# A change to a kernel

A Trainium2 kernel in raw Bass. Each change is traced through the code before it is run; then its result is given, and at the end why.

## The inputs

From the reference program:

~~~python
kernel_name = 'mk_xattn_ffn_d1_seqx_r4_51f25f'
~~~

The reference program's inputs, by name, type and shape:

~~~text
x: float32 [4, 512, 512]
itok_BxS_13_99985: int32 [4, 512]
ctx_2048: float32 [4, 512, 512]
L0_ffn_router_w: float32 [8, 512]
L0_ffn_wg: float32 [8, 512, 512]
L0_ffn_wu: float32 [8, 512, 512]
L0_ffn_wd: float32 [8, 512, 512]
~~~

## The kernel

This version passes the check below. Parts that the changes do not touch are left out, as marked.

~~~python
from contextlib import ExitStack
import concourse.bass as bass
from concourse import mybir
ALU = mybir.AluOpType
ACT = mybir.ActivationFunctionType
X = mybir.AxisListType.X
F32 = mybir.dt.float32
F32R = mybir.dt.float32r
BF16 = mybir.dt.bfloat16
F16 = mybir.dt.float16
I16 = mybir.dt.int16
I32 = mybir.dt.int32
U32 = mybir.dt.uint32
P = 128
N = 2048
D = 512
K = D // P
TILES = N // P
E1, E2 = 4, 8
B1 = TILES + E1 - 1
B2 = TILES + E2 - 1
# ... lines 22 to 24 left out
QMAX = 127.0
CAP = N + P
FILLER_BLOCK = E2 * CAP
SCRATCH_ROWS = FILLER_BLOCK + P
# ... lines 29 to 34 stand in the diff
DVE_COLS = 512
# ... lines 36 to 48 stand in the diff
EXTRA_CUTS = (0, 704, 1376, 2048)
SCALE_PIECES = len(EXTRA_CUTS) - 1
FIRST_PIECE = (3, 11)
EXTRA_SUMS = {FIRST_PIECE[i] + j: (i, j) for i in range(2) for j in range(SUM_PIECES)}
# ... lines 53 to 56 left out
def moe_program(nc, x_in, tokens_in, ctx_in, router_in, weights_in, out):
    with ExitStack() as whole:
        stack = [whole]
        def sb(name, shape, dt):
            return stack[-1].enter_context(nc.sbuf_tensor(name, shape, dt))
        def sem(name):
            return whole.enter_context(nc.semaphore(name))
        x1_rows = nc.dram_tensor("x1_rows", [SCRATCH_ROWS, ROW], F32).ap()
        bank = [whole.enter_context(nc.psum_tensor(f"bank{i}", [P, D], F32)) for i in range(8)]
# ... lines 66 to 72 left out
        row = [sb(f"row{i}", [P, ROW], F32) for i in range(ROWS)]
        squares = sb("squares", [P, D], F32)
        x1T = sb("x1T", [P, D], F32)
        filler = sb("filler", [P, ROW], F32)
        ident = sb("ident", [P, P], F32)
        ident16 = sb("ident16", [P, P], BF16)
        before = sb("before", [P, P], F32)
# ... lines 80 to 85 left out
        iota = sb("iota", [P, P], F32)
# ... lines 87 to 89 left out
        token1 = sb("token1", [P, TILES], F32)
# ... lines 91 to 119 left out
        ln2 = [sb(f"ln2_{i}", [P, 5], F32) for i in range(2)]
# ... lines 121 to 126 left out
        ebase16 = sb("ebase16", [P, E2], BF16)
        early_full = sb("early_full", [P, E2], I32)
        expert_block = sb("expert_block", [P, E2], F32)
# ... lines 130 to 133 left out
        late_first = sb("late_first", [P, RUNS], F32)
        early_reached, late_reached = sb("early_reached", [P, E2 + 2], F32), sb("late_reached", [P, RUNS + 2], F32)
        early_delta, late_delta = sb("early_delta", [P, E2 + 2], F32), sb("late_delta", [P, RUNS + 2], F32)
        expert_step = sb("expert_step", [P, RUNS], F32)
        in_run = [sb(f"in_run{i}", [P, RUNS], F32) for i in range(2)]
        picked = [sb(f"picked{i}", [P, RUNS + 2], F32) for i in range(2)]
# ... lines 140 to 150 stand in the diff
        fac = [sb(f"fac{i}", [P, 3], F32) for i in range(2)]
        with ExitStack() as inner:
            stack.append(inner)
            h = sb("h", [P, D], F32)
# ... lines 155 to 180 left out
        def cols_of(slots, col, n=1):
            if slots[0] < EARLY:
                tile, first = staged[slots[0] // 3], slots[0] % 3
            else:
                tile, first = late_rows, slots[0] - EARLY
            if len(slots) == 1:
                return tile[:, first * ROW + col:first * ROW + col + n]
            three = tile[:, first * ROW:(first + len(slots)) * ROW].rearrange("p (s c) -> p s c", c=ROW)
            return three[:, :, col:col + n]
        hT_ps, pT_ps, x1T_ps, y_ps = bank[0], bank[1], bank[2], bank[3]
        a_ps = [bank[4], bank[5]]
        counts_ps, mean_ps, logits_ps = bank[6][:, 0:E2], bank[6], bank[7]
        tT_ps = bank[0][:, 0:D // 2].bitcast(BF16)
# ... lines 194 to 200 stand in the diff
        iota_read, part_made = sem("iota_read"), sem("part_made")
        consts_ready = sem("consts_ready")
        ctx_in_sem = [sem(f"ctx_in{e}") for e in range(E1)]
        ctx_hi_ready, ctx_lo_ready = sem("ctx_hi_ready"), sem("ctx_lo_ready")
        router_sum_ready, router_mean_ready, centred = (
            sem(n) for n in ("router_sum_ready", "router_mean_ready", "centred"))
        sorting, sort_pe, placing = sem("sorting"), sem("sort_pe"), sem("placing")
        hot_ready, pool_hot_ready = sem("hot_ready"), sem("pool_hot_ready")
        flagged, blocks_hot_ready, pool_hi_ready = sem("flagged"), sem("blocks_hot_ready"), sem("pool_hi_ready")
        table_read, sorted1, experts1_ready, tables1_ready, gathering = (
            sem(n) for n in ("table_read", "sorted1", "experts1_ready", "tables1_ready", "gathering"))
        staged_in = [sem(f"staged_in{i}") for i in range(2)]
        staged_early_in = [sem(f"staged_early_in{i}") for i in range(2)]
        abs_ready, mean_ready, w_mean_ready, w_scale_ready = (
            sem(n) for n in ("abs_ready", "mean_ready", "w_mean_ready", "w_scale_ready"))
        dve_part, act_part, cut_ready = sem("dve_part"), sem("act_part"), sem("cut_ready")
        extra_in, extra_abs_ready, extra_total_ready, extra_mean_ready, extra_scale_ready, extra_part = (
            sem(n) for n in ("extra_in", "extra_abs_ready", "extra_total_ready", "extra_mean_ready", "extra_scale_ready",
                             "extra_part"))
        x_in_sem = [sem(f"x_in{i}") for i in range(RING)]
        stats_ready, moments_ready, var_ready, rstd1_ready = (
            sem(n) for n in ("stats_ready", "moments_ready", "var_ready", "rstd1_ready"))
        h_ready, hT_ready, hT_hi_ready, hT_lo_ready = (sem(n) for n in ("h_ready", "hT_ready", "hT_hi_ready", "hT_lo_ready"))
        a_ready, sil_ready, p_ready = (sem(n) for n in ("a_ready", "sil_ready", "p_ready"))
        pT_ready, pT_hi_ready, pT_lo_ready = (sem(n) for n in ("pT_ready", "pT_hi_ready", "pT_lo_ready"))
        y_ready, x1_ready, mean2_ready, norm2 = (sem(n) for n in ("y_ready", "x1_ready", "mean2_ready", "norm2"))
        squares_ready, largest_ready = sem("squares_ready"), sem("largest_ready")
        x1T_ready, x1T_copied, logits_ready = (sem(n) for n in ("x1T_ready", "x1T_copied", "logits_ready"))
        best_ready, choice_ready, onehot_ready = sem("best_ready"), sem("choice_ready"), sem("onehot_ready")
# ... lines 230 to 240 stand in the diff
            sem(n) for n in ("prod_ready", "amax_ready", "inv_ready", "r_scale_ready", "out_scale_ready"))
        r8_ready, rT_ps_ready, rT_ready = (sem(n) for n in ("r8_ready", "rT_ps_ready", "rT_ready"))
        d_ready, out_ready, out_done = sem("d_ready"), sem("out_ready"), sem("out_done")
        POOL_TILES = 3
        def landed(b):
# ... lines 246 to 251 stand in the diff
            sp.dma_start(token_ids[:, :], tokens_in).then_inc(token_in, 16)
            sp.dma_start(router[:, :], router_in).then_inc(router_landed, 16)
            def load_context(e):
                sp.dma_start(ctx_raw[e], ctx_in[e]).then_inc(ctx_in_sem[e], 16)
            def load_weights(i):
                if i in (2, 3):
                    sp.dma_start(staged_of(i), weights_in[ORDER[i]]).then_inc(staged_early_in[i - 2], 16)
                    return
                if i >= 4:
                    last = i - 4 if i < 6 else i - 2
                    sp.wait_ge(dve_part, last + 1)
                    sp.wait_ge(act_part, last + 1)
                sp.dma_start(staged_of(i), weights_in[ORDER[i]]).then_inc(staged_in[i % 2], 16)
# ... lines 265 to 268 left out
            sp.wait_ge(gathering, 2)
# ... lines 270 to 272 left out
            load_context(3)
            for i in range(4, len(ORDER)):
                load_weights(i)
# ... lines 276 to 281 stand in the diff
                if i == FIRST_PIECE[1] + ABOVE + 1:
                    sp.wait_ge(extra_part, SCALE_PIECES)
                    sp.dma_start(extra, weights_in[EXTRA[1]]).then_inc(extra_in, 16)
            def load(s):
                first = sp.value_load(base[s >= EARLY][s:s + 1, 0:1], min_val=0, max_val=SCRATCH_ROWS - P)
                sp.dma_start(cols_of([s], 0, ROW), x1_rows[bass.ds(first, P)]).then_inc(x1_in[s], 16)
            sp.wait_ge(slots_ready, 1)
            for b in range(EARLY_AFTER - ROWS + 1, EARLY_AFTER + 1):
                sp.wait_ge(row_out[b % ROWS], landed(b))
            for s in range(EARLY):
                if s % 3 == 0:
# ... lines 293 to 315 stand in the diff
            pool.iota(iota_i[:, :], [[1, P]], base=0, channel_multiplier=0).then_inc(made, 1)
            pool.iota(token1_i[:, :], [[P, TILES]], base=1, channel_multiplier=1).then_inc(made, 1)
            pool.memset(ones_wide, 1.0).then_inc(made, 1)
            pool.memset(before[:, :], 0.0).then_inc(made, 1)
            pool.memset(ones[:, :], 1.0).then_inc(made, 1)
            pool.wait_ge(made, 4)
            pool.affine_select(before[:, :], before[:, :], [[-1, P]], ALU.is_ge, 1.0, base=0,
                               channel_multiplier=1).then_inc(made, 1)
            pool.memset(ident[:, :], 0.0).then_inc(made, 1)
            pool.wait_ge(made, 7)
            pool.affine_select(ident[:, :], ident[:, :], [[-1, P]], ALU.not_equal, 1.0, base=0,
                               channel_multiplier=1).then_inc(made, 1)
            pool.memset(half_powers[:, :], -0.5).then_inc(made, 1)
            pool.memset(minus_one[:, :], -1.0).then_inc(made, 1)
            pool.memset(expert_step[:, :], 1.0).then_inc(made, 1)
            pool.memset(filler[:, :], 1.0).then_inc(made, 1)
            pool.wait_ge(made, 11)
            pool.memset(expert_step[:, 0:1], 0.0).then_inc(made, 1)
            pool.memset(expert_step[:, E2:E2 + 1], 1.0 - E2).then_inc(made, 1)
            pool.memset(expert_step[:, 2 * E2:], 0.0).then_inc(made, 1)
            pool.memset(early_first[:, 0:1], 0.0).then_inc(made, 1)
            pool.memset(late_first[:, 0:1], float(EARLY)).then_inc(made, 1)
            for runs, reached, delta in ((E2, early_reached, early_delta), (RUNS, late_reached, late_delta)):
# ... lines 339 to 346 stand in the diff
            pool.wait_ge(iota_read, 1)
            pool.memset(part_of_block, 1.0 / P).then_inc(part_made, 1)
            pool.wait_ge(placing, 1)
            wide = [P, TILES, B1]
# ... lines 351 to 379 left out
            def quantising(b):
                deviation_of(b)
                steps_of(b)
            def deviation_of(b):
                if not 0 <= b < B1:
                    return
                s, r = ln2[b % 2], row[b % ROWS]
                pool.wait_ge(squares_ready, b + 1)
# ... lines 388 to 393 stand in the diff
                pool.wait_ge(norm2, 7 * b + 1)
                pool.wait_ge(largest_ready, b + 1)
                pool.tensor_tensor(r[:, RSTD:INV + 1], s[:, 2:4], half_powers[:, :], ALU.pow).then_inc(norm2, 1)
# ... lines 397 to 404 stand in the diff
                pool.tensor_scalar(r[:, CUBE:CUBE + 1], s[:, 4:5], s[:, 4:5], s[:, 4:5],
                                   ALU.mult, ALU.mult).then_inc(norm2, 1)
            def place(b):
                if not 0 <= b < B1:
                    return
                if b >= ROWS:
                    pool.wait_ge(row_out[b % ROWS], landed(b - ROWS))
# ... lines 412 to 414 left out
            def store(b):
                if not 0 <= b < B1:
                    return
                pool.wait_ge(store_at_ready, b + 1)
                pool.wait_ge(norm2, 7 * b + 7)
                pool.indirect_dma_start(x1_rows, bass.IndirectOffsetOnAxis(ap=store_at[b % ROWS][:, :], axis=0),
                                        row[b % ROWS][:, :], None, bounds_check=SCRATCH_ROWS - 1, oob_is_err=False)\
                    .then_inc(row_out[b % ROWS], 16)
# ... lines 423 to 446 left out
            def factors_of(group):
                slots = list(GROUPS[group])
                few = slice(slots[0], slots[-1] + 1)
                late = slots[0] >= EARLY
                first, n = (EARLY, B2 - EARLY) if late else (0, EARLY)
                gu, gud = (by_slot[late][:, i * n + slots[0] - first:i * n + slots[-1] + 1 - first, None] for i in (0, 1))
# ... lines 453 to 479 stand in the diff
                    output_scale(u - 1)
                if 0 <= u - 4 < B2:
                    scatter(u - 4)
                for group in range(1, len(GROUPS)):
                    if u == GROUPS[group][0] - 1:
                        factors_of(group)
            pool.wait_ge(out_done, 16 * B2)
        @block.scalar
        def _(act):
# ... lines 489 to 536 left out
            def square(b):
# ... lines 538 to 542 left out
                nc.scalar.activation(squares[:, :], row[b % ROWS][:, 0:D], ACT.Square,
                                     bias=row[b % ROWS][:, NEG:NEG + 1],
                                     accum_out=ln2[b % 2][:, 1:2]).then_inc(squares_ready, 1)
# ... lines 546 to 595 left out
            def copy_by_slot(late):
                act.wait_ge(blocks_ready, late + 1)
                nc.scalar.activation(by_slot[late][:, :], by_slot_ps[late], ACT.Copy).then_inc(by_slot_ready, 1)
# ... lines 599 to 647 left out
            relu_square(1)
            quantise_prod(0)
            evict_tT(3)
            for u in range(2, STEPS):
# ... lines 652 to 658 stand in the diff
        @block.vector
        def _(dve):
            chain = sem("chain")
            count = [0]
# ... lines 663 to 666 left out
            dve.wait_ge(made, 2)
# ... lines 668 to 673 left out
            for e in range(1, E1):
                last = dve.tensor_scalar(at_least[:, e * TILES:(e + 1) * TILES], token_ids[:, :],
# ... lines 676 to 682 left out
            dve.wait_ge(made, 3)
            dve.tensor_tensor_scan(scan[:, :], ones_wide, member[:, :], 0.0, ALU.mult, ALU.add)
            link(dve.tensor_reduce(per_expert, m3, X, ALU.add))
            link(dve.tensor_tensor(earlier[:, :], scan[:, :], member[:, :], ALU.subtract))
            dve.sem_inc(sorting, 1)
            dve.wait_ge(router_landed, 16)
            dve.tensor_reduce(router_sum[:, :], router[:, :].rearrange("p (k e) -> p e k", k=K), X,
                              ALU.add).then_inc(router_sum_ready, 1)
# ... lines 691 to 697 stand in the diff
            link(dve.tensor_scalar(blocks, count_ps, 1.0 / P, 0.5 - 0.5 / P, ALU.max, ALU.add))
            link(dve.tensor_tensor(excess, blocks, count_ps, ALU.subtract))
            link(dve.tensor_tensor_scan(excess_sum, ones[:, 0:E1], excess, 0.0, ALU.mult, ALU.add))
            link(dve.tensor_tensor(lift, excess_sum, excess, ALU.subtract))
            wide = [P, E1, TILES]
            rank3 = bank[7][:, 0:E1 * TILES].rearrange("p (e t) -> p e t", e=E1)
# ... lines 704 to 711 left out
            wide = [P, TILES, B1]
            dve.tensor_tensor(block_hot, iota[:, None, 0:B1].to_broadcast(wide),
                              place_block[:, :, None].to_broadcast(wide), ALU.is_equal).then_inc(flagged, 1)
# ... lines 715 to 722 left out
            dve.tensor_scalar(gather1[:, :], table_ps, -1.0, 0.0, ALU.add, ALU.max).then_inc(sorted1, 1)
            wide = [P, B1, E1 - 1]
            started13 = started1[:, :].rearrange("p (b e) -> p b e", b=B1)
            link(dve.tensor_tensor(started13, iota[:, 0:B1, None].to_broadcast(wide),
                                   small[:, 4:5, 1:].to_broadcast(wide), ALU.is_ge))
            link(dve.tensor_reduce(expert1_f[:, :], started13, X, ALU.add))
            dve.tensor_copy(expert1[:, :], expert1_f[:, :]).then_inc(experts1_ready, 1)
            dve.tensor_scalar(pad1[:, :], table_ps, 0.0, BEYOND, ALU.is_equal, ALU.mult).then_inc(tables1_ready, 1)
# ... lines 731 to 737 stand in the diff
            dve.tensor_tensor(router3, router3, router_sum[:, None, :].to_broadcast([P, K, E2]),
                              ALU.subtract).then_inc(centred, 1)
            def low_half(e, part):
                first = part * K * D // 2
                cols = slice(e * K * D + first, e * K * D + first + K * D // 2)
                if part == 0:
                    dve.wait_ge(*((ctx_hi_ready, e + 1) if e < 2 else (pool_hi_ready, e - 1)))
                ins = dve.tensor_tensor(ctx_lo[:, cols], ctx_raw[e][:, first:first + K * D // 2],
# ... lines 746 to 753 left out
            def scale_of(i):
                m = ORDER[i]
                dve.wait_ge(w_mean_ready, i + 1)
                dve.reciprocal(w_scale[:, m:m + 1], w_mean[:, m:m + 1]).then_inc(w_scale_ready, 1)
# ... lines 758 to 771 left out
            def extra_total(x, i):
                dve.wait_ge(extra_abs_ready, SUM_PIECES * (x + 1))
                dve.tensor_reduce(abs_sum[:, 2 * i + 1:2 * i + 2], extra_sum[:, SUM_PIECES * x:SUM_PIECES * (x + 1)],
                                  X, ALU.add).then_inc(extra_total_ready, 1)
# ... lines 776 to 779 left out
            def extra_scale(x):
                m = EXTRA[x]
                dve.wait_ge(extra_mean_ready, x + 1)
                dve.reciprocal(w_scale[:, m:m + 1], w_mean[:, m:m + 1]).then_inc(extra_scale_ready, 1)
# ... lines 784 to 830 left out
            def residual(b):
# ... lines 832 to 834 left out
                if b >= 2:
                    dve.wait_ge(norm2, 7 * (b - 1))
                if b >= ROWS:
                    dve.wait_ge(row_out[b % ROWS], landed(b - ROWS))
                dve.scalar_tensor_tensor(row[b % ROWS][:, 0:D], y_ps[:, :], 1.0, x[b % RING], ALU.mult,
                                         ALU.add, accum_out=ln2[b % 2][:, 0:1]).then_inc(x1_ready, 1)
# ... lines 841 to 846 left out
            def largest(b):
# ... lines 848 to 850 left out
                dve.tensor_scalar(squares[:, :], squares[:, :], 0.0, 1e-37, ALU.max, ALU.max,
                                  accum_out=ln2[b % 2][:, 3:4]).then_inc(largest_ready, 1)
# ... lines 853 to 878 left out
            def next_link(ins):
                count[0] += 1
                ins.then_inc(chain, 1)
            def after_links():
                dve.wait_ge(chain, count[0])
            def slot_tables(late, runs, reached, first, delta):
                one, pick = in_run[late], picked[late]
                after_links()
# ... lines 887 to 904 stand in the diff
                after_links()
                dve.tensor_tensor_reduce(picked[late][:, 0:runs], one[:, 0:runs], gu_mean[:, 0:runs], 1.0, 0.0,
# ... lines 907 to 916 stand in the diff
            def early_slots():
                dve.wait_ge(counted, EARLY_AFTER + 1)
                next_link(dve.tensor_scalar(early_full[:, :], counts_ps, 1.0 / P, 0.5 / P - 0.5, ALU.mult, ALU.add))
                after_links()
                dve.sem_inc(counts_read, 1)
                dve.tensor_tensor(early_delta[:, 1:E2], expert_block[:, 1:], early_full[:, 0:E2 - 1], ALU.subtract)
# ... lines 923 to 932 left out
                next_link(dve.tensor_tensor(taken_full_ends[:, 0:E2], early_left[:, :], early_capped[:, 0:E2],
                                            ALU.subtract))
                yield
                after_links()
                next_link(dve.tensor_scalar(late_delta[:, 0:1], taken_full_ends[:, 0:1], -1.0 - EARLY, None, ALU.add))
                yield
# ... lines 939 to 945 stand in the diff
                after_links()
                dve.sem_inc(counts_read, 1)
                next_link(dve.tensor_tensor_scan(late_first[:, 1:], at[:, E2:], at[:, 0:2 * E2], float(EARLY),
                                                 ALU.add, ALU.subtract))
                dve.tensor_tensor(late_delta[:, 1:2 * E2], at[:, 1:2 * E2], at[:, E2:3 * E2 - 1], ALU.subtract)
                dve.tensor_scalar(late_delta[:, 2 * E2:RUNS], at[:, 3 * E2 - 1:], -1.0, float(FILLER_BLOCK // P),
# ... lines 952 to 955 left out
            def mean_products():
                means = w_mean[:, :].rearrange("p (e k) -> p k e", k=3)
                wide = [P, 2, E2]
                gu, gud = (m[:, 0:2 * E2].rearrange("p (r e) -> p r e", r=2) for m in (gu_mean, gud_mean))
# ... lines 960 to 971 left out
            def quantise(b):
                if not 0 <= b < B2:
                    return
                dve.wait_ge(x1_in[b], 16)
                if b >= 2:
                    dve.wait_ge(tT_ready, b - 1)
                else:
                    dve.wait_ge(hT_ready, B1)
                dve.tensor_scalar(t8[b % 2][:, :], cols_of([b], 0, D), cols_of([b], NEG), cols_of([b], SCALE),
                                  ALU.add, ALU.mult).then_inc(t8_ready, 1)
            def product_of(b):
                if not 0 <= b < B2:
                    return
                dve.wait_ge(u_ready, b + 1)
                dve.wait_ge(relu2_ready, b + 1)
                if b >= 2:
                    dve.wait_ge(r8_ready, b - 1)
                dve.tensor_tensor(prod[b % 2][:, :], u_ps[b % 2][:, :], relu2[:, :], ALU.mult)\
                    .then_inc(prod_ready, 1)
            def largest_product(b):
                if not 0 <= b < B2:
                    return
                dve.wait_ge(prod_ready, b + 1)
                if b >= 2:
                    dve.wait_ge(out_scale_ready, b - 1)
                f = fac[b % 2]
                dve.tensor_reduce(f[:, 0:1], prod[b % 2][:, :], X, ALU.max,
                                  apply_absolute_value=True).then_inc(amax_ready, 1)
            def product_scale(b):
                if not 0 <= b < B2:
                    return
# ... lines 1003 to 1012 stand in the diff
                dve.wait_ge(d_ready, b + 1)
                dve.wait_ge(out_scale_ready, b + 1)
                dve.scalar_tensor_tensor(cols_of([b], 0, D), down_bank(b)[:, :], out_scale[:, b:b + 1],
                                         cols_of([b], 0, D), ALU.mult, ALU.add).then_inc(out_ready, 1)
# ... lines 1017 to 1127 left out
            top_logits(B1 - 1)
            choice(B1 - 1)
            one_hot(B1 - 1)
            quantise(2)
# ... lines 1132 to 1156 stand in the diff
            pe.wait_ge(made, 6)
            pe.wait_ge(sorting, 1)
            width = E1 * TILES
            pe.matmul(bank[7][:, 0:width], before[:, :], member[:, :], start=True, stop=False)
            pe.matmul(bank[7][:, 0:width], ones[:, :], earlier[:, :], start=False, stop=True)
# ... lines 1162 to 1167 left out
            for i in range(TILES - POOL_TILES):
# ... lines 1169 to 1173 left out
                last = pe.matmul(bank[6][:, 0:B1], row_hot[:, POOL_TILES + i, :], block_hot[:, POOL_TILES + i, :],
                                 start=(i == 0), stop=(i == TILES - POOL_TILES - 1))
            last.then_inc(sort_pe, 1)
            pe.wait_ge(table_read, 1)
            pe.wait_ge(consts_ready, 1)
            pe.matmul(counts_ps, ones16[:, :], ebase16[:, :], start=True, stop=True)
            def transpose1(ps, src):
                for k in range(K):
                    last = pe.transpose(ps[:, k * P:(k + 1) * P], src[:, k * P:(k + 1) * P], ident[:, :])
                return last
            def product1(ps, hi, lo, e, b=None):
                pairs = [(hi, ctx_hi), (hi, ctx_lo), (lo, ctx_hi)]
                for n, (left, right) in enumerate(pairs):
# ... lines 1187 to 1192 left out
                    for k in range(K):
                        last = pe.matmul(ps[:, :], left[:, k * P:(k + 1) * P],
# ... lines 1195 to 1247 left out
            def transpose_x1(b):
# ... lines 1249 to 1253 left out
                transpose1(x1T_ps, row[b % ROWS]).then_inc(x1T_ready, 1)
            def logits(b):
# ... lines 1256 to 1260 left out
                for k in range(K):
                    last = pe.matmul(logits_ps[:, 0:E2], x1T[:, k * P:(k + 1) * P],
                                     router[:, k * E2:(k + 1) * E2], start=(k == 0), stop=(k == K - 1))
                last.then_inc(logits_ready, 1)
# ... lines 1265 to 1278 left out
            def transpose2(ps, src):
                for k in range(K):
                    last = pe.transpose(ps[:, k * P:(k + 1) * P], src[:, k * P:(k + 1) * P].bitcast(BF16),
                                        ident16[:, :])
                return last
            def product2(ps, left, e, kind):
                for k in range(K):
                    last = pe.matmul(ps[:, :], left[:, k * P:(k + 1) * P],
# ... lines 1287 to 1290 left out
            def load_ffn_expert(b):
                if not 0 <= b < B2:
                    return
                if b in (0, EARLY):
                    pe.wait_ge(experts2_ready, 1 if b < EARLY else 2)
                ffn_expert[b] = pe.value_load(expert2[b >= EARLY][b:b + 1, 0:1], min_val=0, max_val=E2 - 1)
            def spread_means(late):
                if late:
                    pe.wait_ge(counts_read, 2)
# ... lines 1300 to 1306 stand in the diff
                    return
                pe.wait_ge(t8_ready, b + 1)
                if b >= 1:
                    pe.wait_ge(qT_ready, b)
                else:
                    pe.wait_ge(hT_lo_ready, B1)
                transpose2(tT_ps, t8[b % 2]).then_inc(tT_ready, 1)
            def gate_product(b):
                if not 0 <= b < B2:
                    return
# ... lines 1317 to 1322 left out
                if b == 1:
                    pe.wait_ge(by_slot_ready, 1)
# ... lines 1325 to 1344 left out
            def down_product(b):
                if not 0 <= b < B2:
                    return
                pe.wait_ge(rT_ready, b + 1)
# ... lines 1349 to 1357 stand in the diff
                else:
                    pe.wait_ge(relu_ready, B2 - 1)
                product2(down_bank(b), rT[b % 2], ffn_expert[b], 2).then_inc(d_ready, 1)
            def warm_up(n):
                for _ in range(n):
                    pe.matmul(bank[3][:, :], iota16[:, :], iota16[:, None, :].to_broadcast([P, K, P]),
                              start=True, stop=True)
            sum_mean(0)
# ... lines 1366 to 1417 left out
            load_ffn_expert(3)
            transpose_r(0)
            for u in range(3, B2):
# ... lines 1421 to 1433 stand in the diff
def kernel(x, itok_BxS_13_99985, ctx_2048, L0_ffn_router_w, L0_ffn_wg, L0_ffn_wu, L0_ffn_wd):
    import numpy as np
    import concourse.bacc as bacc
# ... lines 1437 to 1456 left out
~~~

## The check

Each version is built for the chip and then run in the instruction-level simulator with its race detector on. The run must end, and the outputs must be finite and agree with the reference within bounds. A version can fail by a data race, a semaphore race, a deadlock, NaN or inf, wrong values, a read of memory that it has not written, or a refusal by the build. The simulator fills memory that was never written with NaN and refuses most reads of bytes that still belong to an earlier tile.

## Change 1, to the kernel above

~~~diff
--- before.py
+++ after.py
@@ -29,6 +29,7 @@
 ROW = D + 8
 RSTD, INV, SCALE, NEG, TOKEN, CUBE = range(D, D + 6)
 BEYOND = 1.0e9
+MASKED = 1 << 20
 EARLY, EARLY_AFTER = 5, 14
 FULL = 9
 RUNS = 2 * E2 + 1
@@ -36,13 +37,11 @@
 RING, ROWS = 5, 3
 WARM_UP = (4, 5, 4)
 TICKS, STEPS = B1 + 1, B2 + 5
-SIZES = 3
 GROUPS = [range(0, 3), range(3, EARLY), range(EARLY, FULL), range(9, 11), range(11, 15), range(15, 19), range(19, B2)]
 EXTRA = (21, 22)
 ORDER = [m for m in range(MATS) if m not in EXTRA]
 ABOVE = 2
 assert len(ORDER) == TICKS + ABOVE
-FIRST_FILLS = 2
 X_MATRIX = 19
 X_USERS = range(RING - 1, B1, RING)
 SUM_PIECES = 4
@@ -140,11 +139,13 @@
         slot_block = [sb(f"slot_block{i}", [P, 2], F32) for i in range(2)]
         base = [sb(f"base{i}", [P, 1], I32) for i in range(2)]
         expert2 = [sb(f"expert2_{i}", [P, 1], I32) for i in range(2)]
-        bound = sb("bound", [P, E2], I32)
+        run_last = sb("run_last", [P, RUNS], F32)
+        begins = sb("begins", [P, 1], F32)
         gu_mean, gud_mean = sb("gu_mean", [P, RUNS], F32), sb("gud_mean", [P, RUNS], F32)
-        slot_means = [sb(f"slot_means{i}", [P, 2], F32) for i in range(2)]
-        spread = sb("spread", [P, 2 * B2], F32)
-        by_slot = [sb("by_slot0", [P, 2 * EARLY], F32), sb("by_slot1", [P, 2 * (B2 - EARLY)], F32)]
+        slot_means = [sb("slot_means0", [P, 2], F32), sb("slot_means1", [P, 3], F32)]
+        spread = sb("spread", [P, 3 * (B2 - EARLY)], F32)
+        by_slot = [sb("by_slot0", [P, 2 * EARLY], F32), sb("by_slot1", [P, 3 * (B2 - EARLY)], F32)]
+        masked, late_token = sb("masked", [P, B2 - EARLY], I32), sb("late_token", [P, B2 - EARLY], I32)
         cap_scale, down_size = sb("cap_scale", [P, B2], F32), sb("down_size", [P, B2], F32)
         least_max = sb("least_max", [P, B2], F32)
         out_scale = sb("out_scale", [P, B2], F32)
@@ -194,7 +195,7 @@
         g_ps, u_ps = [bank[4], bank[3]], [bank[1], bank[2]]
         rT_ps, d_ps = bank[7][:, 0:D // 2].bitcast(BF16), [bank[5], bank[6]]
         router_ps = bank[4][:, 0:E2]
-        by_slot_ps = [bank[3][:, 0:2 * EARLY], bank[6][:, 256:256 + 2 * (B2 - EARLY)]]
+        by_slot_ps = [bank[3][:, 0:2 * EARLY], bank[0][:, 256:256 + 3 * (B2 - EARLY)]]
         def down_bank(b):
             return {B2 - 2: u_ps[1], B2 - 1: g_ps[1]}.get(b, d_ps[b % 2])
         made, token_in, router_landed = sem("made"), sem("token_in"), sem("router_landed")
@@ -230,11 +231,11 @@
         ranked, index_ready, counted, counts_read = (sem(n) for n in ("ranked", "index_ready", "counted", "counts_read"))
         store_at_ready = sem("store_at_ready")
         row_out = [sem(f"row_out{i}") for i in range(ROWS)]
-        filler_out, bound_ready, filled = sem("filler_out"), sem("bound_ready"), sem("filled")
+        filler_out, masked_ready, late_token_ready = (sem(n) for n in ("filler_out", "masked_ready", "late_token_ready"))
         slots_ready, experts2_ready, blocks_ready = (sem(n) for n in ("slots_ready", "experts2_ready", "blocks_ready"))
         spread_ready, by_slot_ready = sem("spread_ready"), sem("by_slot_ready")
         x1_in = [sem(f"x1_in{s}") for s in range(B2)]
-        sizes = sem("sizes")
+        first_sizes, sizes = sem("first_sizes"), sem("sizes")
         t8_ready, tT_ready, qT_ready = (sem(n) for n in ("t8_ready", "tT_ready", "qT_ready"))
         g_ready, u_ready, relu_ready, relu2_ready = (sem(n) for n in ("g_ready", "u_ready", "relu_ready", "relu2_ready"))
         prod_ready, amax_ready, inv_ready, r_scale_ready, out_scale_ready = (
@@ -246,6 +247,8 @@
             return 16 * (b // ROWS + 1)
         def group_of(s):
             return next(i for i, slots in enumerate(GROUPS) if s in slots)
+        def sizes_of(group):
+            return 3 * group
         block = whole.enter_context(nc.Block())
         @block.sync
         def _(sp):
@@ -276,6 +279,9 @@
                 if i == 5:
                     sp.wait_ge(made, 12)
                     sp.dma_start(x1_rows[FILLER_BLOCK:SCRATCH_ROWS], filler[:, :]).then_inc(filler_out, 16)
+                if i == 12:
+                    heads = x1_rows[0:FILLER_BLOCK].rearrange("(e c) w -> c e w", c=CAP)
+                    sp.dma_start(heads[0:P], filler[:, None, :].to_broadcast([P, E2, ROW])).then_inc(filler_out, 16)
                 if i == FIRST_PIECE[0] + ABOVE + 1:
                     sp.wait_ge(ctx_lo_ready, E1)
                     sp.dma_start(extra, weights_in[EXTRA[0]]).then_inc(extra_in, 16)
@@ -293,23 +299,12 @@
                     sp.wait_ge(dve_part, len(ORDER) - 1 + s // 3)
                     sp.wait_ge(act_part, len(ORDER) - 1 + s // 3)
                 load(s)
-            def fill(e):
-                last = sp.value_load(bound[0:1, e:e + 1], min_val=0, max_val=FILLER_BLOCK - P)
-                sp.dma_start(x1_rows[bass.ds(last, P)], filler[:, :]).then_inc(filled, 16)
-            sp.wait_ge(bound_ready, 1)
-            for e in range(FIRST_FILLS):
-                fill(e)
             sp.wait_ge(slots_ready, 2)
             for b in range(B1 - ROWS, B1):
                 sp.wait_ge(row_out[b % ROWS], landed(b))
             sp.wait_ge(y_ready, B1)
-            for s in range(EARLY, FULL):
-                load(s)
-            for e in range(FIRST_FILLS, E2):
-                fill(e)
-            sp.wait_ge(filled, E2 * 16)
-            sp.wait_ge(filler_out, 16)
-            for s in range(FULL, B2):
+            sp.wait_ge(filler_out, 32)
+            for s in range(EARLY, B2):
                 load(s)
         @block.gpsimd
         def _(pool):
@@ -339,8 +334,9 @@
                 pool.memset(reached[:, runs:runs + 1], 0.0).then_inc(made, 1)
                 pool.memset(delta[:, runs:runs + 1], 0.0).then_inc(made, 1)
                 pool.memset(delta[:, runs + 1:], 1.0).then_inc(made, 1)
-            pool.memset(early_delta[:, 0:1], -1.0).then_inc(made, 1)
+            pool.memset(early_delta[:, 0:1], 0.0).then_inc(made, 1)
             pool.memset(gu_mean[:, 2 * E2:], 1.0).then_inc(made, 1)
+            pool.memset(run_last[:, 2 * E2:], float(FILLER_BLOCK)).then_inc(made, 1)
             pool.memset(gud_mean[:, 2 * E2:], 1.0).then_inc(made, 1)
             for r in row:
                 pool.memset(r[:, CUBE + 1:], 0.0).then_inc(made, 1)
@@ -388,6 +384,10 @@
                 pool.tensor_scalar(s[:, 2:3], s[:, 1:2], 1e-10 / D, 1e-10 * EPS, ALU.mult, ALU.add).then_inc(norm2, 1)
                 pool.tensor_copy(r[:, TOKEN:TOKEN + 1].bitcast(I32), gather1[:, b:b + 1]).then_inc(norm2, 1)
             def steps_of(b):
+                roots_of(b)
+                ratio_of(b)
+                cube_of(b)
+            def roots_of(b):
                 if not 0 <= b < B1:
                     return
                 s, r = ln2[b % 2], row[b % ROWS]
@@ -397,8 +397,17 @@
                 pool.wait_ge(norm2, 7 * b + 3)
                 pool.tensor_scalar(r[:, SCALE:SCALE + 1], r[:, INV:INV + 1], r[:, RSTD:RSTD + 1], QMAX,
                                    ALU.min, ALU.mult).then_inc(norm2, 1)
+            def ratio_of(b):
+                if not 0 <= b < B1:
+                    return
+                s, r = ln2[b % 2], row[b % ROWS]
+                pool.wait_ge(norm2, 7 * b + 3)
                 pool.tensor_scalar(s[:, 4:5], r[:, INV:INV + 1], s[:, 3:4], r[:, RSTD:RSTD + 1],
                                    ALU.mult, ALU.mult).then_inc(norm2, 1)
+            def cube_of(b):
+                if not 0 <= b < B1:
+                    return
+                s, r = ln2[b % 2], row[b % ROWS]
                 pool.wait_ge(norm2, 7 * b + 5)
                 pool.tensor_scalar(s[:, 4:5], s[:, 4:5], 1.0, 1.0 / QMAX, ALU.max, ALU.mult).then_inc(norm2, 1)
                 pool.wait_ge(norm2, 7 * b + 6)
@@ -453,27 +462,44 @@
                 for s in slots:
                     pool.wait_ge(x1_in[s], 16)
                 pool.wait_ge(by_slot_ready, late + 1)
+                if slots[0] == EARLY:
+                    pool.tensor_scalar(masked[:, :], by_slot[1][:, 2 * n:3 * n], token1[:, 0:1], float(MASKED),
+                                       ALU.is_ge, ALU.mult).then_inc(masked_ready, 1)
                 pool.tensor_tensor(cap_scale[:, few, None], cols_of(slots, CUBE), gu, ALU.mult).then_inc(sizes, 1)
                 pool.tensor_tensor(down_size[:, few, None], cols_of(slots, CUBE), gud, ALU.mult).then_inc(sizes, 1)
-                pool.wait_ge(sizes, SIZES * group + 1)
+                pool.wait_ge(sizes, sizes_of(group - 1) + 1)
                 pool.tensor_tensor(least_max[:, few], cap_scale[:, few], minus_one[:, few], ALU.pow).then_inc(sizes, 1)
+                if late:
+                    which = slice(slots[0] - EARLY, slots[-1] + 1 - EARLY)
+                    pool.wait_ge(masked_ready, 1)
+                    pool.tensor_tensor(late_token[:, which, None], cols_of(slots, TOKEN).bitcast(I32),
+                                       masked[:, which, None], ALU.add).then_inc(late_token_ready, 1)
             def output_scale(b):
-                pool.wait_ge(sizes, SIZES * (group_of(b) + 1))
+                if group_of(b) == 0:
+                    pool.wait_ge(first_sizes, 3)
+                else:
+                    pool.wait_ge(sizes, sizes_of(group_of(b)))
                 pool.wait_ge(amax_ready, b + 1)
                 pool.tensor_scalar(out_scale[:, b:b + 1], fac[b % 2][:, 0:1], least_max[:, b:b + 1],
                                    down_size[:, b:b + 1], ALU.max, ALU.mult).then_inc(out_scale_ready, 1)
             def scatter(b):
                 pool.wait_ge(out_ready, b + 1)
-                pool.indirect_dma_start(out, bass.IndirectOffsetOnAxis(ap=cols_of([b], TOKEN).bitcast(I32), axis=0),
+                if b < EARLY:
+                    token = cols_of([b], TOKEN).bitcast(I32)
+                else:
+                    pool.wait_ge(late_token_ready, group_of(b) - group_of(EARLY) + 1)
+                    token = late_token[:, b - EARLY:b - EARLY + 1]
+                pool.indirect_dma_start(out, bass.IndirectOffsetOnAxis(ap=token, axis=0),
                                         cols_of([b], 0, D), None, bounds_check=N - 1, oob_is_err=False)\
                     .then_inc(out_done, 16)
             deviation_of(B1 - 1)
             store(B1 - 3)
-            steps_of(B1 - 1)
             place(B1 - 2)
-            factors_of(0)
+            roots_of(B1 - 1)
+            store(B1 - 2)
+            ratio_of(B1 - 1)
             place(B1 - 1)
-            store(B1 - 2)
+            cube_of(B1 - 1)
             store(B1 - 1)
             for u in range(STEPS):
                 if 0 <= u - 1 < B2:
@@ -652,7 +678,7 @@
                 relu_square(u)
                 if u > 2:
                     evict_tT(u + 1)
-                if u == 3:
+                if u == 4:
                     copy_by_slot(1)
                 evict_rT(u - 2)
                 quantise_prod(u - 1)
@@ -691,7 +717,7 @@
             dve.wait_ge(made, 8)
             dve.tensor_copy(ident16[:, :], ident[:, :])
             dve.tensor_copy(before16[:, :], before[:, :])
-            dve.tensor_scalar(expert_block[:, :], iota[:, 0:E2], float(CAP // P), None, ALU.mult)
+            dve.tensor_scalar(expert_block[:, :], iota[:, 0:E2], float(CAP // P), 1.0, ALU.mult, ALU.add)
             dve.tensor_copy(early_reached[:, E2 + 1:], token1[:, 0:1])
             dve.tensor_copy(late_reached[:, RUNS + 1:], token1[:, 0:1])
             dve.wait_ge(sort_pe, 1)
@@ -731,7 +757,8 @@
             dve.tensor_scalar(valid[:, :], table_ps, 0.0, None, ALU.is_gt).then_inc(table_read, 1)
             dve.tensor_copy(ones16[:, :], ones[:, :])
             dve.tensor_scalar(from16[:, :], before[:, :], -1.0, 1.0, ALU.mult, ALU.add)
-            dve.tensor_scalar(ebase16[:, :], iota[:, 0:E2], float(CAP // P), None, ALU.mult).then_inc(consts_ready, 1)
+            dve.tensor_scalar(ebase16[:, :], iota[:, 0:E2], float(CAP // P), 1.0, ALU.mult,
+                              ALU.add).then_inc(consts_ready, 1)
             router3 = router[:, :].rearrange("p (k e) -> p k e", k=K)
             dve.wait_ge(router_mean_ready, 1)
             link(dve.tensor_scalar(router_sum[:, :], router_ps, 1.0 / D, None, ALU.mult))
@@ -887,18 +914,25 @@
                 next_link(dve.tensor_scalar(reached[:, 0:runs], first[:, 0:runs], token1[:, 0:1], None, ALU.is_lt))
                 yield
                 after_links()
-                next_link(dve.tensor_tensor_reduce(pick[:, 0:runs + 2], reached[:, :], delta[:, :], 1.0, 0.0,
-                                                   ALU.mult, ALU.add, slot_block[late][:, 0:1]))
+                dve.tensor_tensor_reduce(pick[:, 0:runs + 2], reached[:, :], delta[:, :], 1.0, 0.0,
+                                         ALU.mult, ALU.add, slot_block[late][:, 0:1])
+                next_link(dve.tensor_tensor(one[:, 0:runs], reached[:, 0:runs], reached[:, 1:runs + 1], ALU.subtract))
                 yield
                 after_links()
-                dve.tensor_scalar(base[late][:, :], slot_block[late][:, 0:1], float(P), float(FILLER_BLOCK),
-                                  ALU.mult, ALU.min).then_inc(slots_ready, 1)
+                if late:
+                    next_link(dve.tensor_tensor_reduce(picked[0][:, 0:runs], one[:, 0:runs], run_last[:, 0:runs],
+                                                       1.0, 0.0, ALU.mult, ALU.add, begins[:, 0:1]))
+                    after_links()
+                    dve.scalar_tensor_tensor(base[1][:, :], slot_block[1][:, 0:1], float(P), begins[:, 0:1],
+                                             ALU.mult, ALU.min).then_inc(slots_ready, 1)
+                else:
+                    dve.tensor_scalar(base[0][:, :], slot_block[0][:, 0:1], float(P), None,
+                                      ALU.mult).then_inc(slots_ready, 1)
                 next_link(dve.tensor_tensor_reduce(pick[:, 0:runs], reached[:, 0:runs], expert_step[:, 0:runs],
                                                    1.0, 0.0, ALU.mult, ALU.add, slot_block[late][:, 1:2]))
                 yield
                 after_links()
                 dve.tensor_copy(expert2[late][:, :], slot_block[late][:, 1:2]).then_inc(experts2_ready, 1)
-                next_link(dve.tensor_tensor(one[:, 0:runs], reached[:, 0:runs], reached[:, 1:runs + 1], ALU.subtract))
                 yield
             def slot_factors(late, runs, slots):
                 one, n = in_run[late], len(slots)
@@ -907,10 +941,16 @@
                                          ALU.mult, ALU.add, slot_means[late][:, 0:1])
                 next_link(dve.tensor_tensor_reduce(picked[1 - late][:, 0:runs], one[:, 0:runs], gud_mean[:, 0:runs],
                                                    1.0, 0.0, ALU.mult, ALU.add, slot_means[late][:, 1:2]))
+                kinds = 2
+                if late:
+                    kinds = 3
+                    dve.wait_ge(slots_ready, 2)
+                    next_link(dve.scalar_tensor_tensor(slot_means[1][:, 2:3], slot_block[1][:, 0:1], float(P),
+                                                       base[1][:, 0:1], ALU.mult, ALU.subtract))
                 yield
                 after_links()
-                wide = [P, 2, n]
-                dve.tensor_tensor(spread[:, 0:2 * n].rearrange("p (k s) -> p k s", k=2),
+                wide = [P, kinds, n]
+                dve.tensor_tensor(spread[:, 0:kinds * n].rearrange("p (k s) -> p k s", k=kinds),
                                   ident[:, None, slots[0]:slots[0] + n].to_broadcast(wide),
                                   slot_means[late][:, :, None].to_broadcast(wide), ALU.mult).then_inc(spread_ready, 1)
                 yield
@@ -939,7 +979,8 @@
             def late_slots():
                 at = taken_full_ends
                 dve.wait_ge(counted, B1)
-                dve.tensor_copy(bound[:, :], counts_ps).then_inc(bound_ready, 1)
+                next_link(dve.tensor_scalar(run_last[:, 0:2 * E2].rearrange("p (r e) -> p r e", r=2),
+                                            counts_ps[:, None, :].to_broadcast([P, 2, E2]), -float(P), None, ALU.add))
                 dve.tensor_scalar(at[:, E2:2 * E2], counts_ps, 1.0 / P, 0.5 / P - 0.5, ALU.mult, ALU.add)
                 next_link(dve.tensor_scalar(at[:, 2 * E2:], counts_ps, 1.0 / P, 0.5 - 0.5 / P, ALU.mult, ALU.add))
                 yield
@@ -1003,10 +1044,24 @@
                 f = fac[b % 2]
                 dve.wait_ge(amax_ready, b + 1)
                 dve.reciprocal(f[:, 1:2], f[:, 0:1]).then_inc(inv_ready, 1)
-                dve.wait_ge(sizes, SIZES * (group_of(b) + 1))
+                if group_of(b) == 0:
+                    dve.wait_ge(first_sizes, 3)
+                else:
+                    dve.wait_ge(sizes, sizes_of(group_of(b)))
                 dve.wait_ge(inv_ready, b + 1)
                 dve.tensor_scalar(f[:, 2:3], f[:, 1:2], cap_scale[:, b:b + 1], QMAX, ALU.min, ALU.mult)\
                     .then_inc(r_scale_ready, 1)
+            def first_factors():
+                slots = list(GROUPS[0])
+                few = slice(slots[0], slots[-1] + 1)
+                gu, gud = (by_slot[0][:, i * EARLY:i * EARLY + len(slots), None] for i in (0, 1))
+                for s in slots:
+                    dve.wait_ge(x1_in[s], 16)
+                dve.wait_ge(by_slot_ready, 1)
+                dve.tensor_tensor(cap_scale[:, few, None], cols_of(slots, CUBE), gu, ALU.mult).then_inc(first_sizes, 1)
+                dve.tensor_tensor(down_size[:, few, None], cols_of(slots, CUBE), gud, ALU.mult).then_inc(first_sizes, 1)
+                dve.wait_ge(first_sizes, 1)
+                dve.reciprocal(least_max[:, few], cap_scale[:, few]).then_inc(first_sizes, 1)
             def output(b):
                 if not 0 <= b < B2:
                     return
@@ -1132,25 +1187,35 @@
             cut(B1 + ABOVE)
             row_index(B1 - 1)
             product_of(0)
+            first_factors()
             largest_product(0)
             product_scale(0)
             quantise(3)
             late = late_slots()
             next(late)
             product_of(1)
-            for u in range(2, STEPS):
-                next(late, None)
-                next(late, None)
-                if u > 2:
+            for _ in range(4):
+                next(late)
+            largest_product(1)
+            product_scale(1)
+            quantise(4)
+            next(late)
+            product_of(2)
+            largest_product(2)
+            product_scale(2)
+            for _ in late:
+                pass
+            quantise(5)
+            product_of(3)
+            for u in range(4, STEPS):
+                if u > 4:
                     quantise(u + 1)
-                next(late, None)
-                next(late, None)
                 largest_product(u - 1)
-                next(late, None)
+                if u == B2:
+                    output(u - 4)
                 product_scale(u - 1)
-                next(late, None)
-                next(late, None)
-                output(u - 4)
+                if u != B2:
+                    output(u - 4)
                 product_of(u)
         @block.tensor
         def _(pe):
@@ -1300,7 +1365,7 @@
                 else:
                     pe.wait_ge(x1_ready, B1)
                 pe.wait_ge(spread_ready, late + 1)
-                n = 2 * (B2 - EARLY) if late else 2 * EARLY
+                n = 3 * (B2 - EARLY) if late else 2 * EARLY
                 pe.matmul(by_slot_ps[late], ones[:, :], spread[:, 0:n], start=True, stop=True).then_inc(blocks_ready, 1)
             def transpose_q(b):
                 if not 0 <= b < B2:
@@ -1349,9 +1414,7 @@
                 if b == 0:
                     pe.wait_ge(cut_ready, MATS)
                     pe.wait_ge(p_ready, B1 - 1)
-                elif b == 1:
-                    pe.wait_ge(by_slot_ready, 2)
-                elif b < B2 - 2:
+                elif 1 < b < B2 - 2:
                     pe.wait_ge(out_ready, b - 1)
                 elif b == B2 - 2:
                     pe.wait_ge(prod_ready, B2 - 1)
@@ -1421,13 +1484,13 @@
                 gate_product(u)
                 up_product(u)
                 load_ffn_expert(u + 1)
+                if u == 4:
+                    spread_means(1)
                 transpose_q(u + 1)
-                if u == 3:
-                    spread_means(1)
                 transpose_r(u - 2)
                 down_product(u - 3)
+            down_product(B2 - 3)
             transpose_r(B2 - 2)
-            down_product(B2 - 3)
             down_product(B2 - 2)
             transpose_r(B2 - 1)
             down_product(B2 - 1)
~~~

### Trace

1. Hunks in order.
- Constants: `MASKED` added; `SIZES` and `FIRST_FILLS` removed.
- Buffers: `bound` removed; `run_last`, `begins`, `masked`, `late_token` added; `slot_means1`, `spread`, `by_slot1` widened to three kinds.
- PSUM: `by_slot_ps[1]` moves from bank 6 to bank 0, columns 256:310.
- Semaphores: `first_sizes`, `masked_ready`, `late_token_ready` replace `bound_ready`, `filled`; `sizes_of` added.
- SP: head filler DMA at i == 12; fills removed; late loads wait `filler_out` 32.
- Pool: `early_delta[0]` becomes 0, `run_last` memset, `steps_of` split, `factors_of(0)` gone, late masking, scatter index, tail order.
- ACT: `copy_by_slot(1)` at u == 4.
- DVE: +1 in `expert_block` and `ebase16`; `begins`, third factor, `run_last`, `first_factors`, new schedule.
- PE: n = 54, down wait for b == 1 dropped, `spread_means(1)` at u == 4 before `transpose_q(5)`, tail swap.

2. Geometry: N = 2048, CAP = 2176 = 17 blocks, B1 = 19, B2 = 23, RUNS = 17, 18 late slots. `ebase16` = 17e + 1, at most 120, exact in bf16. The all-ones product gives (17e+1)*128, so each expert begins one block later. Its last row stays within 17 blocks: 128 + 2048 = 2176. Head writes cover rows 0..127 of each region, disjoint from the stores.

3. Slot arithmetic. Slot 0: token1 = 1 plus `early_delta[0]` = 0 gives block 1. Between experts, `expert_block[e] - early_full[e-1]` = 17e+1 - (17(e-1)+1+full) = 17 - full, as it should be. Late slot 5: `taken_full_ends[0] - 1 - EARLY` + 6 = the taken end. The uses of `expert_block` in lines 923 to 932 are left out; the printed start and end both carry the +1.

4. Partial blocks. `run_last` = end - P for both run kinds. A full block has block*P <= end - P and keeps its address; a partial block starts at end - P. With fewer than 128 rows it reaches into the head, which is filler and is ordered by `sp.wait_ge(filler_out, 32)`. The two 16-counts make 32 only when both DMAs have landed. Every row read is therefore written. The filler run has `run_last` = FILLER_BLOCK, and `min` caps the base there, inside SCRATCH_ROWS - P.

5. Duplicates. The shift is block*P - base; `by_slot >= token1` marks partitions p < shift, exactly the rows an earlier block or the head holds. Their token becomes at least 2^20 > N - 1, so the scatter skips them. Filler token bits 0x3F800000 plus 2^20 fit int32 and are skipped too. All three operands of the Pool add are int32, and the Trainium skill's GPSIMD page gives an exact integer add for that form. Shapes are [P, n, 1] on each side; no group has length 1.

6. `made`. Filler is the 12th increment, so SP's wait of 12 holds. The new memset is the 26th and shifts the later ones by one. Left-out waits may use totals. DVE reads `run_last[16]` only after many Pool results, such as `norm2`, reached through `counted` and the residuals. These Pool instructions follow the memset, and no early read appears.

7. `first_sizes`: DVE increments three times and waits 1 before the reciprocal; the first increment belongs to `cap_scale`, the first in that queue. Pool and DVE wait for all 3. `sizes`: group 1 ends at 3, group 2 at 6, matching `3 * group`. Pool's `x1_in` waits for slots 0..2 left with `factors_of(0)`; `scatter` waits `out_ready`, behind DVE's own `x1_in` waits.

8. `norm2` for b = 18: deviation 2, pow 3, SCALE 4, ratio 5, cube 6 and 7. The ratio waits 7b+3, the cube 7b+5 and 7b+6. `store(17)` needs only block 17 complete. The order of increments is unchanged.

9. DVE tables. `one` is now formed before `base`, behind the chain. `begins` has `after_links()` before its read. The third factor waits `slots_ready` 2, which covers `base[1]`. `spread` is rewritten only after `first_factors` passed `by_slot_ready` 1, so PE has read the early copy.

10. Deadlock. DVE runs quantise 3, 4, 5 and product 1, 2, 3, then from u = 5 `quantise(u+1)`. No block is missed. PE at u = 4 needs `spread_ready` 2, given before `quantise(5)`; ACT's `evict_tT(5)` needs `transpose_q(5)`, which needs `t8_ready` 6. SP's late loads need only stores and `y_ready`. In the tail, `down_product(20)` needs `out_ready` 19, from `output(18)` at u = 22, and `rT_ready` 21 from ACT at u = 22. At u = 23 `output(19)` needs the PE product of u = 22. No cycle.

11. Bank 6: `down_product(1)` no longer shares it with means. Is the DVE read of the counts still ordered? `spread_means(1)` at PE u = 4 precedes it and waits `counts_read` 2. Closed.

12. Bank 0. `tT_ps` takes fp32 columns 0:256, the means 256:310. `spread_means(1)` follows `gate_product(4)`, which consumes qT of block 4, so ACT's eviction of 4 is over. `transpose_q(5)` precedes ACT's copy through `evict_tT(5)`. It may clear written bits but not the data in columns 256 and up.

13. Is the copy finished before `transpose_q(6)`? That transpose waits `t8_ready` 7 and `qT_ready` 6; the copy comes after `evict_tT(5)` and signals only `by_slot_ready`. DVE's path to `quantise(6)` uses `relu2_ready` 5 and `r8_ready` 3, both before the copy. No printed wait orders the pair; gate lines 1317 to 1322 and up lines 1325 to 1344 are left out. The Trainium skill's PSUM page asks for guarding by bank, since simultaneous access collides. Bytes are disjoint, though. After `qT_ready` 6, PE still has eight 512-column matmuls of gate and up, about 1.7 µs, against a 54-column copy of about 0.2 µs immediately next on ACT. Overlap in time is very unlikely; only a strict order test at bank grain would object.

14. Space: growth is a few hundred bytes; the total cannot be formed.

15. Weighing. Addresses, masking, counts and queues agree. The riskiest access is the copy from bank 0 beside `transpose_q(6)`: no printed line orders it, but no byte is shared and the matmuls of block 5 keep them apart. A pass is somewhat more likely; the alternative is a bank race.

Verdict before the run: it passes the check (chance of passing: 62 in 100).

### Result

The version deadlocked.

~~~text
DeadlockException: Deadlock detected!
simulate(): machine quiescent with 5 timeline(s) still parked — deadlock:
  Core 0: PE waits for ACT, ACT waits for PE.
  Core 0: PE is stuck at I-8218 (FusedRegOps, just before kernel.py:1351): relu_ready (Sem222) is 5 and must be >= 22. ACT I-1789 (Activation, kernel.py:610) would add 1, but comes 1 instruction after I-1788, where ACT is stuck; 17 more instructions would add to it.
  Core 0: ACT is stuck at I-1788 (EventSemaphore, just before kernel.py:610): g_ready (Sem220) is 5 and must be >= 6. PE I-5973 (Matmult, kernel.py:1351) would add 1, but comes 16 instructions after I-8218, where PE is stuck; 17 more instructions would add to it.
  Core 0: PL is stuck at I-1099 (RegisterMove, just before kernel.py:492): out_ready (Sem233) is 1 and must be >= 2. DVE I-3159 (TensorScalarPtr, kernel.py:1070) would add 1, but comes 1 instruction after I-3158, where DVE is stuck; 21 more instructions would add to it.
  Core 0: DVE is stuck at I-3158 (EventSemaphore, just before kernel.py:1070): d_ready (Sem232) is 1 and must be >= 2. PE I-5943 (Matmult, kernel.py:1351) would add 1, but comes 7 instructions after I-8218, where PE is stuck; 21 more instructions would add to it.
  Core 0: SP is stuck at I-8023 (EventSemaphore, just after kernel.py:293): barrier_Pool_Activation_PE_DVE_SP_release (Sem97) is 0 and must be >= 1. PL I-8026 (EventSemaphore) would add 4, but comes 124 instructions after I-1099, where PL is stuck.
~~~

## Trying a fix

PE is parked before line 1351 with `relu_ready` at 5, needing 22. B2 is 23, so 22 is `B2 - 1`, the wait in the last `else` of `down_product`. The changed `elif 1 < b < B2 - 2:` excludes b == 1, the old b == 1 branch is gone, and 1 is not `B2 - 2`, so `down_product(1)` at u = 4 falls into that `else`. ACT is already waiting for `g_ready` 6, which PE posts only afterwards; DVE waits for `d_ready` 2, Pool for `out_ready` 2, and SP at the final barrier. A repair must keep b == 1 out of that `else`. An empty branch would end the cycle; restoring the wait for `by_slot_ready` 2 also orders ACT's bank 0 copy before `transpose_q(6)`, the order that step 13 missed. No other printed branch loses a case.

~~~diff
--- before.py
+++ after.py
@@ -1415,5 +1415,7 @@
                     pe.wait_ge(cut_ready, MATS)
                     pe.wait_ge(p_ready, B1 - 1)
-                elif 1 < b < B2 - 2:
+                elif b == 1:
+                    pe.wait_ge(by_slot_ready, 2)
+                elif b < B2 - 2:
                     pe.wait_ge(out_ready, b - 1)
                 elif b == B2 - 2:
~~~

ACT reached `g_ready` 6 in the failed run, so it had passed `copy_by_slot(1)` at u = 4: the restored wait can be met without `down_product(1)`. Its inputs, `spread_means(1)` and `transpose_q(5)`, precede it on PE. Blocks 2 to 20 keep `out_ready`, and the last two keep their own waits. What remains is whatever the deadlock hid: late masking, scatter, the swapped tail, wrong values or a race on left-out lines. The traced counts agree, so a pass is likely. Chance of passing: 80 in 100.

The patched version passed the check.

The run confirms that block 1's own branch ends the deadlock and that `by_slot_ready` 2 can be met there; the patched version was not run on a chip. The wait also puts ACT's copy before `transpose_q(6)`, but whether the check needs that order was not tested alone. The price is that `down_product(1)` again cannot overlap that copy. An empty branch for block 1 and the wait just before `transpose_q(6)` would leave the two unordered.

## Why change 1 failed

An `else` takes every value that no test above it takes, so narrowing a test moves values down the chain; this is plain code logic. Before the change, `elif b == 1:` took block 1, and without it `elif b < B2 - 2:` would have. The change removed the first and narrowed the second to `1 < b`, so block 1 fell to the wait written for the last block.

A chip would hang too: only a later ReLU raises `relu_ready`, and it depends on PE work behind the wait.

The trace in hindsight. Step 1 went wrong with "down wait for b == 1 dropped": the removed branch was taken for a removed wait. Step 11 is sound in what it says of bank 6, but did not return to the chain. Step 10 ran `down_product` for block 20 but not for block 1, so its "No cycle" is false, and so is step 15's claim that the counts agree. Step 10 also left `slots_ready` 2 and `filler_out` 32 out of what SP's late loads need, which did not matter here.

Apart from the `relu_ready` wait that PE never passes, step 13 rightly found no printed wait between ACT's copy out of bank 0 and `transpose_q(6)`, but then leaned on estimated durations and disjoint bytes. Durations are no ordering, and the Trainium skill's PSUM page makes accesses by two engines at once collide per bank and quadrant, whatever the bytes. The patched version supplies the order: PE waits for `by_slot_ready` 2 in `down_product(1)` at u = 4, ahead of `transpose_q(6)` at u = 5. Whether a version without that order would race was not run.

To carry over. When a branch is removed from or narrowed in an if/elif chain that picks a semaphore wait, run each value that the branch used to take through the whole chain again, and compare the wait it now reaches with the count available at that point.
